# A change to a kernel

A Trainium2 kernel in Tile for eight cores. Each change is traced through the code before it is run; then its result is given, and at the end why.

## The inputs

From the reference program:

~~~python
kernel_name = 'mk_xattn_ffn_d1_seqx_r4_d8befa'
~~~

The reference program's inputs, by name, type and shape, before any split over the cores:

~~~text
x: bfloat16 [8, 256, 512]
ctx_2048: bfloat16 [8, 256, 512]
L0_xattn_time_decay: bfloat16 [512]
L0_xattn_time_first: bfloat16 [512]
L0_ffn_gate_w: bfloat16 [8, 512]
L0_ffn_w1: bfloat16 [8, 512, 2048]
L0_ffn_b1: bfloat16 [8, 2048]
L0_ffn_w2: bfloat16 [8, 2048, 512]
L0_ffn_b2: bfloat16 [8, 512]
~~~

## The kernel

This version passes the check below.

~~~python
import concourse.bass as bass
import concourse.tile as tile
from concourse import mybir
from concourse.masks import make_identity
from concourse.libnrt import get_dma_mask_from_physical, logical_to_physical_core_id, PhysicalAddress
F32 = mybir.dt.float32
BF16 = mybir.dt.bfloat16
F16 = mybir.dt.float16
U32 = mybir.dt.uint32
ACT = mybir.ActivationFunctionType
ALU = mybir.AluOpType
AX = mybir.AxisListType
EPS = 1e-5
UMAX = 75.0
SHIFT = 38.0
PRE = 3
W1_CHUNKS = [[(3, 2), (5, 3), (8, 4), (12, 4)], [(3, 5), (8, 4), (12, 4)]]
TINY = 1e-12
N_ENG = 8
PIECES = [(0, 0, 256), (1, 256, 256), (0, 256, 256), (1, 0, 128), (1, 128, 128)]
AREAS = [(0, 0, 256, (0,)), (1, 256, 256, (1,)), (0, 256, 256, (2,)), (1, 0, 256, (3, 4))]
def input_shard_spec():
    m = ("core_a", "core_b", "hbm")
    return {"x": (m, None, None), "ctx_2048": (m, None, None)}
def _engines(mask, n):
    bits = [e for e in range(16) if mask >> e & 1][:n]
    assert len(bits) == n
    return sum(1 << e for e in bits)
class Pinned:
    def __init__(self, tc, eng):
        self.tc, self.eng = tc, eng
    def __getattr__(self, name):
        f = getattr(self.eng, name)
        return lambda *a, **k: self.tc.keep_in_program_order(f(*a, **k))
def kernel(tc, ins, outs):
    nc = tc.nc
    x, ctx = ins["x"], ins["ctx_2048"]
    td, tf = ins["L0_xattn_time_decay"], ins["L0_xattn_time_first"]
    gw, w1, b1 = ins["L0_ffn_gate_w"], ins["L0_ffn_w1"], ins["L0_ffn_b1"]
    w2, b2 = ins["L0_ffn_w2"], ins["L0_ffn_b2"]
    out = outs[0]
    with tc.sbuf_pool(name="sb", bufs=1) as sb, tc.sbuf_pool(name="wk", bufs=2) as wk:
        every = sb.tile([1, 8, 8], F32, name="every")
        gat = [sb.tile([128, 8, n], BF16, name=f"gat{i}") for i, (_, _, n, _) in enumerate(AREAS)]
        with tc.collective(
            replica_groups=[list(range(8))],
            shared_outs=[every[:], *[t[:] for t in gat]],
            sems=7,
        ) as cc:
            body(tc, nc, cc, sb, wk, every, gat, x, ctx, td, tf, gw, w1, b1, w2, b2, out)
def body(tc, nc, cc, sb, wk, every, gat, x, ctx, td, tf, gw, w1, b1, w2, b2, out):
    P = 128
    xt = sb.tile([P, 2, 512], BF16, name="xt")
    vt = sb.tile([P, 2, 512], BF16, name="vt")
    tdu = sb.tile([8, P], BF16, name="tdu")
    gwt = sb.tile([8, 512], BF16, name="gwt")
    b1t = sb.tile([P, P], BF16, name="b1t")
    pre = sb.tile([P, 8, 4, PRE * P], BF16, name="pre", tag="pre")
    xv = x[0].rearrange("(a p) c -> p a c", p=P)
    nc.sync.dma_start(out=xt[:, 0], in_=xv[:, 0])
    nc.scalar.dma_start(out=xt[:, 1], in_=xv[:, 1])
    nc.scalar.preload_act_table_set("natural_log_exp_and_others")
    nc.sync.dma_start(out=tdu[0:4, :], in_=td.rearrange("(g p) -> g p", p=P))
    nc.scalar.dma_start(out=tdu[4:8, :], in_=tf.rearrange("(g p) -> g p", p=P))
    nc.sync.dma_start(out=vt[:], in_=ctx[0].rearrange("(a p) c -> p a c", p=P))
    nc.sync.dma_start(out=gwt[:], in_=gw[:, :])
    nc.sync.dma_start(out=b1t[:], in_=b1.rearrange("e (f p) -> (e f) p", p=P))
    for e in range(8):
        nc.sync.dma_start(
            out=pre[:, e], in_=w1[e, :, 0 : PRE * P].rearrange("(kc p) f -> p kc f", p=P)
        )
    V, S, G_, T = (Pinned(tc, e) for e in (nc.vector, nc.scalar, nc.gpsimd, nc.tensor))
    idb = sb.tile([P, P], BF16, name="idb")
    make_identity(nc, idb[:])
    idh = sb.tile([P, P], F16, name="idh")
    V.tensor_copy(idh[:], idb[:])
    eps = sb.tile([P, 1], F32, name="eps")
    V.memset(eps[:], EPS)
    ones = sb.tile([P, P], BF16, name="ones")
    V.memset(ones[:], 1.0)
    h_tok = sb.tile([P, 2, 512], F32, name="h_tok")
    hnT = sb.tile([P, 4, 256], BF16, name="hnT")
    L = sb.tile([P, 2, 8], F32, name="L")
    b1T = sb.tile([P, P], F32, name="b1T")
    sel = sb.tile([1, 8], U32, name="sel")
    with tc.psum_pool(name="ps1", bufs=1) as ps1:
        AB = sb.tile([P, 4, 2, 257], BF16, name="AB")
        G_.memset(AB[:, :, 1, 0:1], TINY)
        st = sb.tile([P, 2, 6], F32, name="st")
        mv = sb.tile([P, 2, 2], F32, name="mv")
        rstd = sb.tile([P, 2], F32, name="rstd")
        xn = sb.tile([P, 2, 512], F16, name="xn")
        xT = ps1.tile([P, 4, 256], BF16, name="xT", tag="xT")
        vT = [ps1.tile([P, 2, 256], BF16, name=f"vT{i}", tag=t) for i, t in enumerate(("vT", "hK1"))]
        xS = sb.tile([P, 4, 256], BF16, name="xS")
        vS = sb.tile([P, 4, 256], BF16, name="vS")
        tdT = ps1.tile([P, 8], BF16, name="tdT", tag="hL")
        for a in range(2):
            for g in range(4):
                T.transpose(xT[:, g, a * P : (a + 1) * P], xt[:, a, g * P : (g + 1) * P], idb[:])
        T.transpose(tdT[:], tdu[:], idb[0:8, 0:8])
        def v_in(i):
            for g in range(2):
                for a in range(2):
                    c = (2 * i + g) * P
                    T.transpose(vT[i][:, g, a * P : (a + 1) * P], vt[:, a, c : c + P], idb[:])
        def norm(a, g):
            c = slice(g * 256, g * 256 + 256)
            V.tensor_scalar(
                xn[:, a, c], xt[:, a, c], mv[:, a, 0:1], rstd[:, a : a + 1], ALU.subtract, ALU.mult
            )
        kT = [ps1.tile([P, 256], F16, name=f"kT{g}", tag=f"kT{g}")[:] for g in range(2)]
        k23 = ps1.tile([P, 2, 256], F16, name="k23", tag="hK0")
        kT.extend((k23[:, 0], k23[:, 1]))
        def k_in(g, a):
            T.transpose(kT[g][:, a * P : (a + 1) * P], xn[:, a, g * P : (g + 1) * P], idh[:])
        par = sb.tile([P, 4], F32, name="par")
        eu = sb.tile([P, 4], F32, name="eu")
        dec = sb.tile([P, 4], F32, name="dec")
        for a in range(2):
            V.bn_stats(st[:, a], xt[:, a])
            if a == 1:
                V.tensor_scalar(par[:], tdT[:, 4:8], -UMAX, UMAX, ALU.max, ALU.min)
                S.activation(eu[:], par[:], ACT.Exp)
            V.bn_aggr(mv[:, a], st[:, a])
            S.activation(rstd[:, a : a + 1], mv[:, a, 1:2], ACT.Ln, bias=eps[:])
            if a == 1:
                S.activation(dec[:], tdT[:, 0:4], ACT.Exp)
            S.activation(rstd[:, a : a + 1], rstd[:, a : a + 1], ACT.Exp, scale=-0.5)
        S.activation(dec[:], dec[:], ACT.Exp, scale=-1.0)
        v_in(0)
        norm(0, 0)
        k_in(0, 0)
        k_in(1, 0)
        norm(0, 1)
        norm(1, 0)
        k_in(2, 0)
        k_in(3, 0)
        k_in(0, 1)
        k_in(1, 1)
        v_in(1)
        ru = sb.tile([P, 4], F32, name="ru")
        V.tensor_scalar(ru[:], par[:], 0.0, None, ALU.max)
        V.tensor_copy(xS[:, 0:2], xT[:, 0:2])
        nmr = sb.tile([P, 1], F32, name="nmr")
        D = [sb.tile([P, P], BF16, name=f"D{g}") for g in range(4)]
        for g in range(4):
            G_.tensor_scalar(D[g][:], idb[:], eu[:, g : g + 1], None, ALU.mult)
            if g == 0:
                G_.tensor_scalar(nmr[:], mv[:, 1, 0:1], rstd[:, 1:2], -1.0, ALU.mult, ALU.mult)
        S.copy(vS[:, 0], vT[0][:, 0])
        S.activation(
            xn[:, 1, 256:512], xt[:, 1, 256:512], ACT.Identity, bias=nmr[:], scale=rstd[:, 1:2]
        )
        S.copy(vS[:, 1], vT[0][:, 1])
        yT = sb.tile([P, 4, 256], BF16, name="yT")
        gT = sb.tile([P, 4, 16], BF16, name="gT")
        st2 = sb.tile([P, 2, 2, 6], F32, name="st2")
        M = sb.tile([P, 4], F32, name="M")
        bia = sb.tile([P, 4], F32, name="bia")
        F1 = sb.tile([P, 4, 256], BF16, name="F1")
        t1 = sb.tile([P, 4, 256], BF16, name="t1")
        nS = sb.tile([P, 3, 256], BF16, name="nS")
        r = sb.tile([P, 4, 256], BF16, name="r")
        lden = sb.tile([P, 4, 256], F32, name="lden")
        def early(n, tag):
            e = ps1.tile([P, 512], F32, name="early", tag=tag)
            for _ in range(n):
                T.matmul(e[:], idb[:], xt[:, 0], start=True, stop=True)
        def k_max(g):
            V.reduce_max(M[:, g : g + 1], kT[g], axis=AX.X, negate=True)
        def k_bias(g, n=1):
            V.scalar_tensor_tensor(
                bia[:, g : g + n], M[:, g : g + n], SHIFT, ru[:, g : g + n], ALU.add, ALU.subtract
            )
        def k_exp(g):
            S.activation(F1[:, g], kT[g], ACT.Exp, bias=bia[:, g : g + 1])
            G_.tensor_tensor(t1[:, g], F1[:, g], vS[:, g], ALU.mult)
        def scan(g, i, src):
            V.tensor_tensor_scan(
                AB[:, g, i, 1:257], dec[:, g : g + 1].to_broadcast([P, 256]), src[:, g], 0.0, ALU.mult, ALU.add
            )
        def sum2(dst, g, i, src):
            T.matmul(dst[:], idb[:], AB[:, g, i, 0:256], start=True, stop=False)
            T.matmul(dst[:], D[g][:], src[:, g], start=False, stop=True)
        def den(g):
            d = ps1.tile([P, 256], F32, name=f"den{g}", tag=("hK1", "hL")[g % 2])
            sum2(d, g, 1, F1)
            S.activation(lden[:, g], d[:], ACT.Ln)
        def inv(g):
            S.activation(r[:, g], lden[:, g], ACT.Exp, scale=-1.0)
        def num(g):
            n = ps1.tile([P, 256], F32, name=f"num{g}", tag=("m1", "vT")[g % 2])
            sum2(n, g, 0, t1)
            return n
        def y_pool(g, n):
            S.copy(nS[:, g], n[:])
            inv(g)
            G_.tensor_tensor(yT[:, g], nS[:, g], r[:, g], ALU.mult)
        def logit(src, g, first=False, last=False, halves=(0, 1)):
            for a in halves:
                T.matmul(
                    ST[:, a], src[:, g, a * P : (a + 1) * P], gT[:, g],
                    start=(first and a == 0), stop=(last and a == 1),
                )
        def h_add(g, halves=(0, 1)):
            for a in halves:
                T.matmul(
                    (hK, hX)[g // 2][a][:, g % 2 * P : (g % 2 + 1) * P],
                    yT[:, g, a * P : (a + 1) * P], idb[:], start=False, stop=(g % 2 == 1),
                )
        def x_part(i, a, tag):
            h = ps1.tile([P, 256], F32, name=f"h{i}{a}", tag=f"{tag}{a}")
            T.matmul(h[:], idb[:], xt[:, a, i * 256 : (i + 1) * 256], start=True, stop=False)
            return h
        def early(n, tag):
            e = ps1.tile([P, 512], F32, name="early", tag=tag)
            for _ in range(n):
                T.matmul(e[:], idb[:], xt[:, 0], start=True, stop=True)
        k_in(2, 1)
        k_in(3, 1)
        gP = ps1.tile([P, 4, 8], BF16, name="gP", tag="m1")
        for g in range(4):
            T.transpose(gP[:, g], gwt[:, g * P : (g + 1) * P], idb[0:8, 0:8])
        early(2, "hL")
        gTb = sb.tile([P, 4, 8], BF16, name="gTb")
        k_max(0)
        k_bias(0)
        k_max(1)
        V.reduce_max(M[:, 2:4], k23[:], axis=AX.X, negate=True)
        k_bias(1)
        k_exp(0)
        S.copy(gTb[:], gP[:])
        S.copy(vS[:, 2:4], vT[1][:])
        G_.tensor_scalar(AB[:, :, 0, 0:1], vS[:, :, 0:1], TINY, None, ALU.mult)
        k_exp(1)
        gm = ps1.tile([P, 8], F32, name="gm", tag="m1")
        for g in range(4):
            T.matmul(gm[:], ones[:], gTb[:, g], start=(g == 0), stop=(g == 3))
        b1P = ps1.tile([P, P], BF16, name="b1P", tag="hL")
        T.transpose(b1P[:], b1t[:], idb[:])
        early(1, "hK1")
        scan(0, 1, F1)
        k_bias(2, 2)
        gmS = sb.tile([P, 1, 8], F32, name="gmS")
        g32 = sb.tile([P, 4, 8], F32, name="g32")
        S.mul(gmS[:, 0], gm[:], 1.0 / 512)
        S.copy(b1T[:], b1P[:])
        G_.tensor_tensor(g32[:], gTb[:], gmS[:].to_broadcast([P, 4, 8]), ALU.subtract)
        k_exp(2)
        k_exp(3)
        den(0)
        scan(0, 0, t1)
        n0 = num(0)
        y_pool(0, n0)
        scan(1, 1, F1)
        den(1)
        scan(1, 0, t1)
        n1 = num(1)
        y_pool(1, n1)
        G_.tensor_copy(gT[:, :, 0:8], g32[:])
        G_.tensor_tensor(gT[:, :, 8:16], g32[:], gT[:, :, 0:8], ALU.subtract)
        scan(2, 1, F1)
        den(2)
        hX = [x_part(1, 0, "kT"), x_part(1, 1, "kT")]
        hK = [x_part(0, 0, "hK")]
        scan(3, 1, F1)
        inv(2)
        den(3)
        inv(3)
        scan(2, 0, t1)
        n2 = num(2)
        hK.append(x_part(0, 1, "hK"))
        S.copy(xS[:, 2:4], xT[:, 2:4])
        h_add(0)
        scan(3, 0, t1)
        h_add(1)
        n3 = num(3)
        V.tensor_tensor(yT[:, 2], n2[:], r[:, 2], ALU.mult)
        V.bn_stats(st2[:, 0, 0], hK[0][:])
        ST = ps1.tile([P, 2, 16], F32, name="ST", tag="hL")
        for g in range(2):
            logit(xS, g, first=(g == 0))
            logit(yT, g)
        h_add(2)
        for a in range(2):
            c = slice(a * P, (a + 1) * P)
            V.tensor_tensor(yT[:, 3, c], n3[:, c], r[:, 3, c], ALU.mult)
            h_add(3, (a,))
        V.bn_stats(st2[:, 1, 0], hK[1][:])
        S.copy(h_tok[:, 0, 0:256], hK[0][:])
        for g in range(2, 4):
            logit(xS, g)
            logit(yT, g, last=(g == 3))
        for a in range(2):
            V.bn_stats(st2[:, a, 1], hX[a][:])
        warm = ps1.tile([P, PRE * P], F32, name="warm", tag="xT")
        def spin(e):
            T.matmul(warm[:], idb[:], pre[:, e, 0, :], start=True, stop=True)
        mv2 = sb.tile([P, 2, 2], F32, name="mv2")
        rs2 = sb.tile([P, 2], F32, name="rs2")
        stS = sb.tile([P, 2, 16], F32, name="stS")
        S.copy(stS[:], ST[:])
        S.copy(h_tok[:, 0, 256:512], hX[0][:])
        Lr = sb.tile([P, 2, 8], F32, name="Lr")
        G_.tensor_tensor(Lr[:], stS[:, :, 0:8], stS[:, :, 8:16], ALU.add)
        for a in range(2):
            V.bn_aggr(mv2[:, a], st2[:, a])
        S.activation(rs2[:], mv2[:, :, 1], ACT.Ln, bias=eps[:])
        S.activation(rs2[:], rs2[:], ACT.Exp, scale=-0.5)
        ls = ps1.tile([1, 8], F32, name="ls", tag="m1")
        for a in range(2):
            T.matmul(ls[:], rs2[:, a : a + 1], Lr[:, a], start=(a == 0), stop=(a == 1))
        for a in range(2):
            G_.tensor_scalar(L[:, a], Lr[:, a], rs2[:, a : a + 1], None, ALU.mult)
        hn = sb.tile([P, 2, 512], BF16, name="hn")
        def hn_part(c):
            V.tensor_scalar(
                hn[:, 0, c * 256 : (c + 1) * 256], h_tok[:, 0, c * 256 : (c + 1) * 256], mv2[:, 0, 0:1], rs2[:, 0:1],
                ALU.subtract, ALU.mult,
            )
        nmr2 = sb.tile([P, 1], F32, name="nmr2")
        V.scalar_tensor_tensor(nmr2[:], mv2[:, 1, 0:1], -1.0, rs2[:, 1:2], ALU.mult, ALU.mult)
        mine = sb.tile([1, 8], F32, name="mine")
        V.tensor_copy(mine[:], ls[:])
        for c in range(2):
            hn_part(c)
            S.activation(
                hn[:, 1, c * 256 : (c + 1) * 256], (hK, hX)[c][1][:], ACT.Identity, bias=nmr2[:], scale=rs2[:, 1:2]
            )
        inc = cc.remote_dma_broadcast_einops(
            every[:], mine[:], remote_sem=cc.sems[0], repeat="R p f -> S p R f", local_sem=cc.sems[6]
        )
        cc.wait_inc(
            cc.sems[6], nc.gpsimd.remote_dma_broadcast_local_sem_inc,
            acquire_for_writing=[mine[:]], block_collective=True,
        )
        cc.wait_inc(cc.sems[0], inc, acquire=[every[:]])
        hnP = [ps1.tile([P, 2, 256], BF16, name=f"hnP{i}", tag=t) for i, t in enumerate(("vT", "m1"))]
        for e in range(8):
            T.matmul(warm[:, 0:96], idb[:], pre[:, e, 0, 0:96], start=True, stop=True)
        for i in range(2):
            for a in range(2):
                for g in range(2):
                    c = (2 * i + g) * P
                    T.transpose(hnP[i][:, g, a * P : (a + 1) * P], hn[:, a, c : c + P], idb[:])
        S.copy(hnT[:, 0:2], hnP[0][:])
        for c in range(2):
            S.copy(h_tok[:, 1, c * 256 : (c + 1) * 256], (hK, hX)[c][1][:])
        S.preload_act_table_set("gelu_apprx_tanh_and_others")
        tot = sb.tile([1, 8], F32, name="tot")
        V.reduce_sum(tot[:], every[:].rearrange("p s e -> p e s"), axis=AX.X)
        top = sb.tile([1, 8], F32, name="top")
        V.max(top[:], tot[:])
        V.max_index(sel[:], top[:], tot[:])
        V.tensor_copy(hnT[:, 2:4], hnP[1][:])
        w1s = [
            [sb.tile([P, 4, n * P], BF16, name=f"w1s{k}{c}") for c, (_, n) in enumerate(W1_CHUNKS[k])]
            for k in range(2)
        ]
        w2s = [sb.tile([P, 16, 512], BF16, name=f"w2s{k}") for k in range(2)]
        es, ep, ev = [], [], []
        def load_w1(k, c):
            f0, n = W1_CHUNKS[k][c]
            nc.sync.dma_start(
                out=w1s[k][c][:],
                in_=w1[bass.ds(es[k], 1), :, f0 * P : (f0 + n) * P].rearrange(
                    "o (kc p) f -> p (o kc) f", p=P
                ),
            )
        def load_w2(k, c):
            nc.sync.dma_start(
                out=w2s[k][:, c * 4 : (c + 1) * 4],
                in_=w2[bass.ds(es[k], 1), c * 512 : (c + 1) * 512, :].rearrange(
                    "o (f p) d -> p (o f) d", p=P
                ),
            )
        def experts(engine):
            _, v = nc.values_load_multi_w_load_instructions(
                sel[0:1, 0:2], engines=[engine], min_val=0, max_val=7,
                skip_runtime_bounds_check_because="max_index over 8 values is below 8",
            )
            return v
        es.extend(experts(mybir.EngineType.SP))
        b2r = sb.tile([1, 2, 512], BF16, name="b2r")
        load_w1(0, 0)
        for k in range(2):
            nc.sync.dma_start(out=b2r[:, k], in_=b2[bass.ds(es[k], 1), :])
        for k in range(2):
            for c in range(1 - k, len(W1_CHUNKS[k])):
                load_w1(k, c)
        b2s = sb.tile([P, 2, 512], BF16, name="b2s")
        for c in range(4):
            load_w2(0, c)
        for c in range(4):
            load_w2(1, c)
        ev.extend(experts(mybir.EngineType.DVE))
        b1sel = sb.tile([P, 2, 16], F32, name="b1sel")
        for k in range(2):
            nc.vector.tensor_copy(b1sel[:, k], b1T[:, bass.ds(ev[k] * 16, 16)])
        dl = sb.tile([P, 2, 1], F32, name="dl")
        nc.vector.tensor_copy(dl[:], L[:, :, bass.ds(ev[0], 1)])
        nc.vector.tensor_tensor(dl[:], dl[:], L[:, :, bass.ds(ev[1], 1)], ALU.subtract)
        rw = sb.tile([P, 2, 2], F32, name="rw")
        G = [sb.tile([P, 16, 256], BF16, name=f"G{k}") for k in range(2)]
        SA = [sb.tile([P, 4, 8, P], BF16, name=f"SA{k}") for k in range(2)]
        SB = [sb.tile([P, 4, 8, 256], BF16, name=f"SB{k}", tag=("pre", "SB")[k]) for k in range(2)]
        acc = h_tok
        blocks = []
        def mm1(k, ft):
            ps = ps1.tile([P, 256], F32, name="hps", tag=("hL", "vT", "m1", "xT")[len(blocks) % 4])
            blocks.append((k, ft))
            for kc in range(4):
                if ft < PRE:
                    w = pre[:, bass.ds(ep[k], 1), kc, ft * P : (ft + 1) * P].rearrange("p o f -> p (o f)")
                else:
                    c = max(i for i, (f0, _) in enumerate(W1_CHUNKS[k]) if f0 <= ft)
                    f = ft - W1_CHUNKS[k][c][0]
                    w = w1s[k][c][:, kc, f * P : (f + 1) * P]
                T.matmul(ps[:], w, hnT[:, kc], start=(kc == 0), stop=(kc == 3))
            nc.scalar.activation(
                G[k][:, ft], ps[:], ACT.Gelu_apprx_tanh, bias=b1sel[:, k, ft : ft + 1]
            )
        def A(k, a, i):
            return G[k][:, 8 * i : 8 * i + 8, a * P : (a + 1) * P]
        def B(k, i, c):
            return w2s[k][:, 8 * i : 8 * i + 8, c * 256 : (c + 1) * 256]
        def sa(k, i, eng, r=slice(0, 8)):
            x, y, op = (
                (A(k, 1, 0), A(k, 1, 1), ALU.add),
                (SA[k][:, 0], A(k, 0, 0), ALU.subtract),
                (A(k, 0, 0), A(k, 1, 0), ALU.subtract),
                (A(k, 0, 1), SA[k][:, 1], ALU.subtract),
            )[i - 1]
            eng.tensor_tensor(SA[k][:, i - 1, r], x[:, r], y[:, r], op)
        def sb_(k, i, eng, r=slice(0, 8)):
            x, y = (
                (B(k, 0, 1), B(k, 0, 0)),
                (B(k, 1, 1), SB[k][:, 0]),
                (B(k, 1, 1), B(k, 0, 1)),
                (B(k, 1, 0), SB[k][:, 1]),
            )[i - 1]
            eng.tensor_tensor(SB[k][:, i - 1, r], x[:, r], y[:, r], ALU.subtract)
        banks = {}
        free = ["hK0", "hK1", "kT0", "kT1", "hL", "vT", "m1", "xT"]
        def pr(k, i, c0=0, n=256):
            if (k, i) not in banks:
                free.append(free.pop(0))
                banks[k, i] = ps1.tile([P, 256], F32, name=f"pr{k}{i}", tag=free[-1])
            return banks[k, i][:, c0 : c0 + n]
        def prod(k, i, c0=0, n=256):
            l, r = {
                1: (A(k, 0, 0), B(k, 0, 0)),
                2: (A(k, 0, 1), B(k, 1, 0)),
                5: (SA[k][:, 0], SB[k][:, 0]),
                6: (SA[k][:, 1], SB[k][:, 1]),
                7: (SA[k][:, 2], SB[k][:, 2]),
                3: (SA[k][:, 3], B(k, 1, 1)),
                4: (A(k, 1, 1), SB[k][:, 3]),
            }[i]
            for f in range(8):
                T.matmul(pr(k, i, c0, n), l[:, f], r[:, f, c0 : c0 + n], start=(f == 0), stop=(f == 7))
        def part(a, c0, n=256):
            return acc[:, a, c0 : c0 + n]
        def add(k, src, a, c0, o=None):
            dst = part(a, c0, src.shape[-1])
            V.scalar_tensor_tensor(dst if o is None else o, src, rw[:, k, a : a + 1], dst, ALU.mult, ALU.add)
        def add_far(k, src, a, c0):
            t = wk.tile([P, 256], F32, name="far", tag="far", bufs=4)
            S.activation(t[:], src, ACT.Copy, scale=rw[:, k, a : a + 1])
            G_.tensor_tensor(part(a, c0), part(a, c0), t[:], ALU.add)
        p1 = [sb.tile([P, 256], F32, name=f"p1{k}") for k in range(2)]
        u2 = [sb.tile([P, 256], F32, name=f"u2{k}") for k in range(2)]
        u3 = [sb.tile([P, 256], F32, name=f"u3{k}") for k in range(2)]
        ov = out.rearrange("r (a p) c -> a p r c", a=2)
        o_area = [sb.tile([P, n], BF16, name=f"o{j}") for j, (_, _, n, _) in enumerate(AREAS)]
        def final(i, src):
            a, c0, n = PIECES[i]
            j = next(j for j, q in enumerate(AREAS) if i in q[3])
            a0, d0 = AREAS[j][1:3]
            o = o_area[j][:, c0 - a0 : c0 - a0 + n]
            add(1, src, a, c0, o)
            for arm in tc.SwitchCoreId([mybir.EngineType.Pool, mybir.EngineType.SP, mybir.EngineType.Activation]):
                rank = arm.logical % 8
                if rank == 0:
                    if i != AREAS[j][3][-1]:
                        continue
                    for q in AREAS[j][3]:
                        cc.wait_inc(cc.sems[1 + q], 7 * N_ENG, acquire=[gat[j][:]])
                    nc.scalar.dma_start(out=ov[a, :, 0, a0 : a0 + d0], in_=o_area[j][:])
                    nc.sync.dma_start(out=ov[a, :, 1:8, a0 : a0 + d0], in_=gat[j][:, 1:8])
                else:
                    me = int(arm) % 128
                    to = logical_to_physical_core_id(arm.logical - rank, arm.node_id_4, trn_type="TRN2")
                    pa = PhysicalAddress.from_phys(to, node_id=arm.node_id_4)
                    cc.remote_dma(
                        gat[j][:, rank, c0 - a0 : c0 - a0 + n],
                        o,
                        remote_sem=cc.sems[1 + i],
                        pid=pa.pnc,
                        routing_id=pa.rid,
                        dma_engine_mask=_engines(get_dma_mask_from_physical(me, to), N_ENG),
                    )
        ep.extend(experts(mybir.EngineType.PE))
        for k in range(2):
            for ft in range(PRE):
                mm1(k, ft)
        for ft in range(PRE, 16):
            mm1(0, ft)
        nc.scalar.activation(rw[:, 0, :], dl[:, :, 0], ACT.Tanh, scale=0.5)
        nc.scalar.activation(rw[:, 1, :], dl[:, :, 0], ACT.Tanh, scale=-0.5)
        nc.vector.tensor_scalar(rw[:], rw[:], 0.5, 0.5, ALU.mult, ALU.add)
        G_.partition_broadcast(b2s[:], b2r[:])
        for a in range(2):
            for k in range(2):
                V.scalar_tensor_tensor(
                    acc[:, a], b2s[:, k], rw[:, k, a : a + 1], acc[:, a], ALU.mult, ALU.add,
                )
        for i in (3, 1, 2, 4):
            sa(0, i, V)
        lo, hi = slice(0, 4), slice(4, 8)
        for ft in range(PRE, 16):
            mm1(1, ft)
            if ft == 7:
                sa(1, 3, G_)
            if ft == 11:
                sa(1, 1, G_, lo)
        sa(1, 1, G_, hi)
        sa(1, 2, G_)
        sa(1, 4, G_)
        sb_(0, 1, V)
        prod(0, 1)
        S.copy(p1[0][:], pr(0, 1))
        add_far(0, pr(0, 1), 0, 0)
        prod(0, 2)
        add_far(0, pr(0, 2), 0, 0)
        sb_(0, 2, V, lo)
        sb_(0, 2, V, hi)
        prod(0, 5)
        add_far(0, pr(0, 5), 0, 256)
        add_far(0, pr(0, 5), 1, 256)
        sb_(0, 3, V)
        prod(0, 6)
        V.tensor_tensor(u2[0][:], pr(0, 6), p1[0][:], ALU.add)
        prod(0, 7)
        sb_(0, 4, G_)
        V.tensor_tensor(u3[0][:], pr(0, 7), u2[0][:], ALU.add)
        prod(0, 3)
        sb_(1, 1, V)
        add(0, u2[0][:], 0, 256)
        add(0, pr(0, 3), 0, 256)
        prod(1, 1)
        S.copy(p1[1][:], pr(1, 1))
        prod(1, 2)
        sb_(1, 2, V, lo)
        add(1, pr(1, 1), 0, 0)
        add(0, u3[0][:], 1, 256)
        sb_(1, 2, V, hi)
        prod(1, 5)
        final(0, pr(1, 2))
        sb_(1, 3, V)
        prod(1, 6)
        add(1, pr(1, 5), 1, 256)
        add(1, pr(1, 5), 0, 256)
        V.tensor_tensor(u2[1][:], pr(1, 6), p1[1][:], ALU.add)
        prod(1, 7)
        V.tensor_tensor(u3[1][:], pr(1, 7), u2[1][:], ALU.add)
        final(1, u3[1][:])
        prod(1, 3)
        sb_(1, 4, V)
        add(1, u2[1][:], 0, 256)
        final(2, pr(1, 3))
        prod(0, 4)
        add(0, u3[0][:], 1, 0)
        add(1, u3[1][:], 1, 0)
        add(0, pr(0, 4), 1, 0)
        prod(1, 4, 0, P)
        final(3, pr(1, 4, 0, P))
        prod(1, 4, P, P)
        final(4, pr(1, 4, P, P))
~~~

## The check

Each version is built for the chip and then run in the instruction-level simulator with its race detector on. The run must end, and the outputs must be finite and agree with the reference within bounds. A version can fail by a data race, a semaphore race, a deadlock, NaN or inf, wrong values, a read of memory that it has not written, or a refusal by the build. The simulator fills memory that was never written with NaN and refuses most reads of bytes that still belong to an earlier tile. Tile gives a tile its slot at its first write; tiles of one tag take their slots in the order in which the code first writes them, while other ready work may be reordered; a deadlock over slots is found when the kernel is built. The race detector takes semaphore waits and drains, with what follows from them, as order. Queue order serves between TensorE's matmuls and transposes, except in the row-tile case below; on another engine it does not order a compute instruction's write after an earlier compute instruction's read, whatever the distance. It also counts as data races, when nothing orders them, two engines on one PSUM bank and 32-partition quadrant, reads included; two matmuls from different row tiles of one tiling mode into one bank and quadrant; and two Pool instructions in which different Q7 cores both read or both write the same 16 partitions, the cores being counted from each operand's start partition. A wait on an engine's compute instruction covers its earlier compute instructions. Most reads of SBUF or PSUM bytes last written under another tensor's name are refused, padding included.

## Change 1, to the kernel above

~~~diff
--- before.py
+++ after.py
@@ -72,6 +72,8 @@
     V, S, G_, T = (Pinned(tc, e) for e in (nc.vector, nc.scalar, nc.gpsimd, nc.tensor))
     idb = sb.tile([P, P], BF16, name="idb")
     make_identity(nc, idb[:])
+    b2r = sb.tile([P, 2, 512], BF16, name="b2r")
+    G_.memset(b2r[:], 0.0)
     idh = sb.tile([P, P], F16, name="idh")
     V.tensor_copy(idh[:], idb[:])
     eps = sb.tile([P, 1], F32, name="eps")
@@ -382,13 +384,12 @@
             )
             return v
         es.extend(experts(mybir.EngineType.SP))
-        b2r = sb.tile([1, 2, 512], BF16, name="b2r")
-        load_w1(0, 0)
+        for c in range(len(W1_CHUNKS[0])):
+            load_w1(0, c)
         for k in range(2):
-            nc.sync.dma_start(out=b2r[:, k], in_=b2[bass.ds(es[k], 1), :])
-        for k in range(2):
-            for c in range(1 - k, len(W1_CHUNKS[k])):
-                load_w1(k, c)
+            nc.sync.dma_start(out=b2r[0:P:32, k], in_=b2[bass.ds(es[k], 1), :].to_broadcast([4, 512]))
+        for c in range(len(W1_CHUNKS[1])):
+            load_w1(1, c)
         b2s = sb.tile([P, 2, 512], BF16, name="b2s")
         for c in range(4):
             load_w2(0, c)
@@ -403,8 +404,8 @@
         nc.vector.tensor_tensor(dl[:], dl[:], L[:, :, bass.ds(ev[1], 1)], ALU.subtract)
         rw = sb.tile([P, 2, 2], F32, name="rw")
         G = [sb.tile([P, 16, 256], BF16, name=f"G{k}") for k in range(2)]
-        SA = [sb.tile([P, 4, 8, P], BF16, name=f"SA{k}") for k in range(2)]
-        SB = [sb.tile([P, 4, 8, 256], BF16, name=f"SB{k}", tag=("pre", "SB")[k]) for k in range(2)]
+        SA = [sb.tile([P, 4, 4, 2, P], BF16, name=f"SA{k}") for k in range(2)]
+        SB = [sb.tile([P, 4, 4, 2, 256], BF16, name=f"SB{k}", tag=("pre", "SB")[k]) for k in range(2)]
         acc = h_tok
         blocks = []
         def mm1(k, ft):
@@ -422,33 +423,37 @@
                 G[k][:, ft], ps[:], ACT.Gelu_apprx_tanh, bias=b1sel[:, k, ft : ft + 1]
             )
         def A(k, a, i):
-            return G[k][:, 8 * i : 8 * i + 8, a * P : (a + 1) * P]
+            return G[k].rearrange("p (c i j) t -> p c i j t", i=2, j=2)[:, :, i, :, a * P : (a + 1) * P]
         def B(k, i, c):
-            return w2s[k][:, 8 * i : 8 * i + 8, c * 256 : (c + 1) * 256]
-        def sa(k, i, eng, r=slice(0, 8)):
+            return w2s[k].rearrange("p (c i j) d -> p c i j d", i=2, j=2)[:, :, i, :, c * 256 : (c + 1) * 256]
+        def sa(k, i, eng, c=slice(0, 4)):
             x, y, op = (
                 (A(k, 1, 0), A(k, 1, 1), ALU.add),
                 (SA[k][:, 0], A(k, 0, 0), ALU.subtract),
                 (A(k, 0, 0), A(k, 1, 0), ALU.subtract),
                 (A(k, 0, 1), SA[k][:, 1], ALU.subtract),
             )[i - 1]
-            eng.tensor_tensor(SA[k][:, i - 1, r], x[:, r], y[:, r], op)
-        def sb_(k, i, eng, r=slice(0, 8)):
+            eng.tensor_tensor(SA[k][:, i - 1, c], x[:, c], y[:, c], op)
+        def sb_(k, i, c):
             x, y = (
                 (B(k, 0, 1), B(k, 0, 0)),
                 (B(k, 1, 1), SB[k][:, 0]),
                 (B(k, 1, 1), B(k, 0, 1)),
                 (B(k, 1, 0), SB[k][:, 1]),
             )[i - 1]
-            eng.tensor_tensor(SB[k][:, i - 1, r], x[:, r], y[:, r], ALU.subtract)
+            V.tensor_tensor(SB[k][:, i - 1, c], x[:, c], y[:, c], ALU.subtract)
+        def sums_b(k, c):
+            for i in (1, 3, 2, 4):
+                sb_(k, i, c)
         banks = {}
         free = ["hK0", "hK1", "kT0", "kT1", "hL", "vT", "m1", "xT"]
-        def pr(k, i, c0=0, n=256):
+        def pr(k, i):
             if (k, i) not in banks:
                 free.append(free.pop(0))
                 banks[k, i] = ps1.tile([P, 256], F32, name=f"pr{k}{i}", tag=free[-1])
-            return banks[k, i][:, c0 : c0 + n]
-        def prod(k, i, c0=0, n=256):
+            return banks[k, i]
+        def prod(k, i, cs=range(4), cols=slice(0, 256), dst=None):
+            dst = pr(k, i) if dst is None else dst
             l, r = {
                 1: (A(k, 0, 0), B(k, 0, 0)),
                 2: (A(k, 0, 1), B(k, 1, 0)),
@@ -458,17 +463,25 @@
                 3: (SA[k][:, 3], B(k, 1, 1)),
                 4: (A(k, 1, 1), SB[k][:, 3]),
             }[i]
-            for f in range(8):
-                T.matmul(pr(k, i, c0, n), l[:, f], r[:, f, c0 : c0 + n], start=(f == 0), stop=(f == 7))
+            for c in cs:
+                for f in range(2):
+                    T.matmul(
+                        dst[:], l[:, c, f], r[:, c, f, cols], start=(c == 0 and f == 0), stop=(c == 3 and f == 1)
+                    )
         def part(a, c0, n=256):
             return acc[:, a, c0 : c0 + n]
         def add(k, src, a, c0, o=None):
             dst = part(a, c0, src.shape[-1])
             V.scalar_tensor_tensor(dst if o is None else o, src, rw[:, k, a : a + 1], dst, ALU.mult, ALU.add)
+        def far(src, scale=None):
+            t = wk.tile([P, 256], F32, name="far", tag="far", bufs=4)
+            if scale is None:
+                S.copy(t[:], src)
+            else:
+                S.activation(t[:], src, ACT.Copy, scale=scale)
+            return t[:]
         def add_far(k, src, a, c0):
-            t = wk.tile([P, 256], F32, name="far", tag="far", bufs=4)
-            S.activation(t[:], src, ACT.Copy, scale=rw[:, k, a : a + 1])
-            G_.tensor_tensor(part(a, c0), part(a, c0), t[:], ALU.add)
+            G_.tensor_tensor(part(a, c0), part(a, c0), far(src, rw[:, k, a : a + 1]), ALU.add)
         p1 = [sb.tile([P, 256], F32, name=f"p1{k}") for k in range(2)]
         u2 = [sb.tile([P, 256], F32, name=f"u2{k}") for k in range(2)]
         u3 = [sb.tile([P, 256], F32, name=f"u3{k}") for k in range(2)]
@@ -510,7 +523,8 @@
         nc.scalar.activation(rw[:, 0, :], dl[:, :, 0], ACT.Tanh, scale=0.5)
         nc.scalar.activation(rw[:, 1, :], dl[:, :, 0], ACT.Tanh, scale=-0.5)
         nc.vector.tensor_scalar(rw[:], rw[:], 0.5, 0.5, ALU.mult, ALU.add)
-        G_.partition_broadcast(b2s[:], b2r[:])
+        for k in range(2):
+            V.stream_shuffle(b2s[:, k], b2r[:, k], [0] * 32)
         for a in range(2):
             for k in range(2):
                 V.scalar_tensor_tensor(
@@ -518,63 +532,62 @@
                 )
         for i in (3, 1, 2, 4):
             sa(0, i, V)
-        lo, hi = slice(0, 4), slice(4, 8)
         for ft in range(PRE, 16):
             mm1(1, ft)
-            if ft == 7:
-                sa(1, 3, G_)
-            if ft == 11:
-                sa(1, 1, G_, lo)
-        sa(1, 1, G_, hi)
-        sa(1, 2, G_)
-        sa(1, 4, G_)
-        sb_(0, 1, V)
-        prod(0, 1)
-        S.copy(p1[0][:], pr(0, 1))
-        add_far(0, pr(0, 1), 0, 0)
-        prod(0, 2)
-        add_far(0, pr(0, 2), 0, 0)
-        sb_(0, 2, V, lo)
-        sb_(0, 2, V, hi)
+            if ft % 4 == 3:
+                for i in (3, 1, 2, 4):
+                    sa(1, i, G_, ft // 4)
+        for c in range(4):
+            sums_b(0, c)
+        prod(0, 1, range(3))
+        prod(0, 2, range(3))
+        prod(0, 1, (3,))
+        prod(0, 2, (3,))
+        S.copy(p1[0][:], pr(0, 1)[:])
+        add_far(0, pr(0, 1)[:], 0, 0)
+        add_far(0, pr(0, 2)[:], 0, 0)
+        sums_b(1, 0)
         prod(0, 5)
-        add_far(0, pr(0, 5), 0, 256)
-        add_far(0, pr(0, 5), 1, 256)
-        sb_(0, 3, V)
+        add_far(0, pr(0, 5)[:], 0, 256)
+        add_far(0, pr(0, 5)[:], 1, 256)
         prod(0, 6)
-        V.tensor_tensor(u2[0][:], pr(0, 6), p1[0][:], ALU.add)
+        G_.tensor_tensor(u2[0][:], far(pr(0, 6)[:]), p1[0][:], ALU.add)
         prod(0, 7)
-        sb_(0, 4, G_)
-        V.tensor_tensor(u3[0][:], pr(0, 7), u2[0][:], ALU.add)
+        add_far(0, u2[0][:], 0, 256)
+        G_.tensor_tensor(u3[0][:], far(pr(0, 7)[:]), u2[0][:], ALU.add)
+        sums_b(1, 1)
         prod(0, 3)
-        sb_(1, 1, V)
-        add(0, u2[0][:], 0, 256)
-        add(0, pr(0, 3), 0, 256)
-        prod(1, 1)
-        S.copy(p1[1][:], pr(1, 1))
-        prod(1, 2)
-        sb_(1, 2, V, lo)
-        add(1, pr(1, 1), 0, 0)
-        add(0, u3[0][:], 1, 256)
-        sb_(1, 2, V, hi)
+        add_far(0, pr(0, 3)[:], 0, 256)
+        prod(1, 1, range(3))
+        prod(1, 2, range(3))
+        sums_b(1, 2)
+        prod(1, 1, (3,))
+        prod(1, 2, (3,))
+        sb_(1, 1, 3)
+        S.copy(p1[1][:], pr(1, 1)[:])
+        add_far(0, u3[0][:], 1, 0)
+        add_far(0, u3[0][:], 1, 256)
+        for i in (3, 2):
+            sb_(1, i, 3)
+        add(1, pr(1, 1)[:], 0, 0)
+        final(0, pr(1, 2)[:])
+        sb_(1, 4, 3)
         prod(1, 5)
-        final(0, pr(1, 2))
-        sb_(1, 3, V)
+        add(1, pr(1, 5)[:], 1, 256)
+        add(1, pr(1, 5)[:], 0, 256)
         prod(1, 6)
-        add(1, pr(1, 5), 1, 256)
-        add(1, pr(1, 5), 0, 256)
-        V.tensor_tensor(u2[1][:], pr(1, 6), p1[1][:], ALU.add)
+        V.tensor_tensor(u2[1][:], pr(1, 6)[:], p1[1][:], ALU.add)
+        add(1, u2[1][:], 0, 256)
         prod(1, 7)
-        V.tensor_tensor(u3[1][:], pr(1, 7), u2[1][:], ALU.add)
+        V.tensor_tensor(u3[1][:], pr(1, 7)[:], u2[1][:], ALU.add)
         final(1, u3[1][:])
+        add(1, u3[1][:], 1, 0)
         prod(1, 3)
-        sb_(1, 4, V)
-        add(1, u2[1][:], 0, 256)
-        final(2, pr(1, 3))
+        final(2, pr(1, 3)[:])
         prod(0, 4)
-        add(0, u3[0][:], 1, 0)
-        add(1, u3[1][:], 1, 0)
-        add(0, pr(0, 4), 1, 0)
-        prod(1, 4, 0, P)
-        final(3, pr(1, 4, 0, P))
-        prod(1, 4, P, P)
-        final(4, pr(1, 4, P, P))
+        add(0, pr(0, 4)[:], 1, 0)
+        for i in range(2):
+            free.append(free.pop(0))
+            last = ps1.tile([P, P], F32, name=f"last{i}", tag=free[-1])
+            prod(1, 4, cols=slice(i * P, (i + 1) * P), dst=last)
+            final(3 + i, last[:])
~~~

### Trace

1. The diff hunk by hunk.
 - Hunk 1: `b2r` becomes `[P, 2, 512]`, is allocated early and is zeroed by Pool.
 - Hunk 2: the order of the SP loads changes; the `b2` rows go to `b2r[0:P:32, k]` with a broadcast source.
 - Hunk 3: `SA` and `SB` become `[P, 4, 4, 2, ...]`.
 - Hunk 4: `A`, `B`, `sa`, `sb_` and `prod` use blocks of 4 f-tiles split (i, j); `sums_b` and a `prod` by parts are new.
 - Hunk 5: `far` is split out of `add_far`, on the `far` tag with 4 slots.
 - Hunk 6: `stream_shuffle` replaces `partition_broadcast`.
 - Hunk 7: the tail is reordered, more adds move to ScalarE and Pool, and two tiles `last0`, `last1` replace the halves of `pr14`.

2. Space. `b2r` costs 2·512·2 = 2048 bytes per partition. The old `[1, 2, 512]` tile reserved the same bytes on every partition. `SA` stays at 4·8·128·2 = 8192 bytes and `SB` at 16384, under the 24576 of tag `pre`. No growth.

3. Does the shuffle read unwritten bytes? `V.stream_shuffle(b2s[:, k], b2r[:, k], [0] * 32)` reads 128 partitions. `G_.memset(b2r[:], 0.0)` wrote all of them under that name, and the DMA then rewrites partitions 0, 32, 64 and 96. Tile tracks memset to DMA (WAW) and DMA to shuffle (RAW). Mask 0 takes each quadrant's first partition, which holds the expert's row, so all 128 partitions of `b2s` get `b2[e_k]`. The Trainium skill's VectorE page lists STREAM_SHUFFLE for bf16 in SBUF, a 32-way permute, so the dtype is served.

4. Is the DMA legal? The destination's dim 0 steps 32 rows with count 4, then a run of 512. The Trainium skill's DMA page takes the partition from dim 0 and faults only partition steps in later dims; the one-row rule for dim 0 is stated for compute engines. The source repeats one row with step 0, and that page allows a source to repeat. Destination elements are named once, and both sides have a slowest dim of 4, so four engines share it.

5. W1 loads. The old set was (0,0), then (0,1..3), then (1,0..1). The new one is (0,0..3), then (1,0..1), so no chunk is lost or doubled.

6. Does the contraction still pair up? `A(k, a, i)` gives f-tile 4c+2i+j, and `B(k, i, c)` gives the same 4c+2i+j. For i=0 these are tiles 0,1,4,5,8,9,12,13; for i=1, tiles 2,3,6,7,10,11,14,15. The union is 0..15, paired identically on both sides.

7. Operand shapes. `sa(0, i, V)` with `slice(0, 4)` gives `[P, 4, 2, 128]`: free steps 1024, 256 and 1. That is three free dims, and the partition is carried apart, so a 3-D tensor_tensor pattern holds it. The int form gives `[P, 2, 128]`, `sb_` gives `[P, 2, 256]`, and the matmul operands are `l[:, c, f]` = `[P, 128]` and `r[:, c, f, cols]` = `[P, 256]` or `[P, 128]`. All inputs start at partition 0. `G[k].rearrange` is called on the tile without `[:]`; whether the tile object offers that is not shown by a kernel line, a small build doubt.

8. Are the sums written before they are read? In the loop `ft % 4 == 3` fires at 3, 7, 11, 15, giving c = 0, 1, 2, 3. Block 0 needs `G[1]` tiles 0..3; 0..2 came from the first loop and 3 from the `mm1` just issued. Block 3 needs 12..15, and 15 has just been issued. Order 3, 1, 2, 4 puts `SA[:, 0]` before sum 2 and `SA[:, 1]` before sum 4. `sums_b` uses the same order. For k=1, c=3 the pieces come as 1, 3, 2, then 4 after `final(0, ...)`; all are issued before `prod(1, 5)`, and `prod(1, 4)` comes last. On Pool every operand starts at partition 0, so each core keeps its own 16 partitions.

9. Matmul groups. `prod(0, 1, range(3))` starts at c=0, f=0; `prod(0, 2, range(3))` opens another group; then `(3,)` closes each at c=3, f=1. Would one start clear the other's bits? `pr01` is on hK0 and `pr02` on hK1, and the pair `pr11`/`pr12` is on m1/xT. The Trainium skill's PSUM page limits the clear to one bank, so neither group is harmed.

10. Bank rotation by hand: 01 hK0, 02 hK1, 05 kT0, 06 kT1, 07 hL, 03 vT, 11 m1, 12 xT, 15 hK0, 16 hK1, 17 kT0, 13 kT1, 04 hL, last0 vT, last1 m1. For the second round, `pr15` waits on ScalarE reads of `pr01`, `pr16` on `far(pr02)`, `pr17` on two reads of `pr05`, `pr13` on `far(pr06)`, `pr04` on `far(pr07)`, last0 on `far(pr03)`, and last1 on the copy and `add` of `pr11`. All those readers come earlier in program order. On the first round hL, vT, m1, xT wait on the last gelus of `mm1`, and hK/kT on norm work long issued.

11. Can the far slots lock up? ScalarE writes far for 01, 02, 05, 05, 06, u2, 07, 03, u3, u3. The fifth takes slot 0 after Pool's first add. far(u2[0]) needs Pool's `u2`, whose inputs are far(06) and `p1[0]`, both earlier. far(u3[0]) needs Pool's `u3` from far(07), earlier too. Pool consumes in the order ScalarE produces, and Pool's preceding `sa(1, ...)` waits only on gelus and on Pool's own earlier sums. No cycle is formed.

12. VectorE against TensorE. The first write of `SB[0]` takes the `pre` slot once the six `mm1` with ft < 3 have read it, and those precede everything. Later V work waits only on PE products issued earlier, or on w2 loads. After `final(0, ...)` nothing but the final arms is put on ScalarE or Pool, so the waits of rank 0 hold back no product.

13. Values by quarter. 00: p1+p2 for both experts, finished by `final(0)`. 01: k=0 p5, u2, p3; k=1 p5, u2, then `final(2)` with p3. 11: k=0 p5, u3; k=1 p5, then `final(1)` with u3. 10: u3[0], u3[1], p4 of k=0, then `final(3)` and `final(4)` on columns 0..127 and 128..255, which match `PIECES`. Each term appears once, with its own `rw`. The `add_far(0, u3[0][:], 1, 256)` precedes `final(1)`, so no update is lost.

14. Are two readers of one bank left unordered? `pr11` is read by ScalarE's copy and VectorE's `add`; Tile serializes a same-bank pair of engines within one tensor. `acc` is updated by Pool and VectorE on overlapping parts, tracked by access. The removed `partition_broadcast` had only tracked dependencies, and the remote semaphores 0..6 are untouched.

15. Weighing. No certain fault is found; the leading doubts are build matters, the strided and broadcast DMA of `b2` and the tile-level `rearrange`. The riskiest new access is the 128-partition read by `stream_shuffle`, closed by `G_.memset(b2r[:], 0.0)` together with the four-row DMA. The forecast is that the version should pass.

Verdict before the run: it passes the check (chance of passing: 82 in 100).

### Result

The version passed the check.

## Why change 1 passed

A near version read memory that it had not written, or went out of bounds:

~~~text
concourse.bass_interp.WorkerFailure: Worker process crashed during simulation: 1 (exit code 1), 2 (exit code 1), 3 (exit code 1), 4 (exit code 1), 5 (exit code 1), 6 (exit code 1), 7 (exit code 1), 8 (exit code 1)
Worker 1 raised RuntimeError: Attempt to read data for sbuf tensor b2r_432 (id: 73) accessed memory that's partially uninitialized
(The other workers' errors are in this exception's `raised`, and on stderr.)
~~~

From that version to this one:

~~~diff
--- before.py
+++ after.py
@@ -73,4 +73,6 @@
     idb = sb.tile([P, P], BF16, name="idb")
     make_identity(nc, idb[:])
+    b2r = sb.tile([P, 2, 512], BF16, name="b2r")
+    G_.memset(b2r[:], 0.0)
     idh = sb.tile([P, P], F16, name="idh")
     V.tensor_copy(idh[:], idb[:])
@@ -383,5 +385,4 @@
             return v
         es.extend(experts(mybir.EngineType.SP))
-        b2r = sb.tile([P, 2, 512], BF16, name="b2r")
         for c in range(len(W1_CHUNKS[0])):
             load_w1(0, c)
~~~

The most fragile place is `V.stream_shuffle(b2s[:, k], b2r[:, k], [0] * 32)`. The mask `[0] * 32` uses only the first row of each 32-partition quadrant, but the instruction's operand is all 128 partitions of `b2r`. The DMA into `b2r[0:P:32, k]` writes four of them, 0, 32, 64 and 96, so 124 rows depend on another writer. Here that writer is `G_.memset(b2r[:], 0.0)`, issued under the same name before the DMA; Tile tracks memset, DMA and shuffle in that order.

The near version declares `b2r` later and has no memset. Its run stops with "Attempt to read data for sbuf tensor b2r_432 (id: 73) accessed memory that's partially uninitialized". The message does not name the reader, but the near version differs only in the lines shown, and the shuffle is the one instruction in the code that reads `b2r`. The deciding rule, that most reads of unwritten memory are refused, this shuffle's among them, comes from the check and this message. Whether the chip would have returned right values without the memset was not run.

The other risks close in the code: `A` and `B` index the same f-tile 4c+2i+j on both sides, the two open accumulation groups lie in different banks, and each of the ten `far` tiles has its Pool reader in the same order.

The trace in hindsight. The forecast was right. Step 3 decided it: it matched the shuffle's 128 partitions with the memset, and step 15 named that access as the riskiest.

Three steps contain false words. Step 5 says "then (1,0..1)" for both the old and the new loads; `W1_CHUNKS[1]` has three entries, so both are (1,0..2), and no chunk is lost. Step 8 says "`sums_b` uses the same order" as 3, 1, 2, 4; it runs 1, 3, 2, 4, which still writes `SB[:, 0]` before sum 2 and `SB[:, 1]` before sum 4. Step 12 says "Later V work waits only on PE products issued earlier, or on w2 loads"; VectorE also waits on ScalarE's `p1[1]` for `u2[1]`, and on Pool's `add_far` updates of `acc`. Those are issued earlier, so the absence of a cycle stands.

The pass settles, for the build and simulator, step 7's doubt about `G[k].rearrange` and step 15's about the strided, broadcast DMA.

To carry over. When a broadcast is replaced by a shuffle, compare the partitions its operand covers, not those its mask uses, with the partitions written under that name before it.
